# A change to a kernel

A Trainium2 kernel in raw Bass. Each change is traced through the code before it is run; then its result is given, and at the end why.

## The inputs

From the reference program:

~~~python
kernel_name = 'mk_cond_resid_d4_seqx_r2_0e01d8'
~~~

The reference program's inputs, by name, type and shape:

~~~text
x: float32 [128, 128, 512]
itok_B_0_7: int32 [128]
condB_deltat: float32 [128]
itok_B_0_63: int32 [128]
itok_B_0_8: int32 [128]
L0_cond_weight: float32 [8, 512, 512]
L0_cond_bias: float32 [8, 512]
L1_cond_amplitudes: float32 [64]
L1_cond_frequencies: float32 [64]
L2_cond_W: float32 [64, 512, 512]
L2_cond_b: float32 [64, 512]
L3_cond_W1: float32 [10, 512, 128]
L3_cond_b1: float32 [10, 128]
L3_cond_W2: float32 [10, 128, 512]
L3_cond_b2: float32 [10, 512]
L3_cond_gamma: float32 [10, 512]
L3_cond_beta: float32 [10, 512]
~~~

## The kernel

This version passes the check below.

~~~python
import concourse.bass as bass
from concourse import mybir
from contextlib import ExitStack
fp32 = mybir.dt.float32
fp32r = mybir.dt.float32r
i32 = mybir.dt.int32
ALU = mybir.AluOpType
ACT = mybir.ActivationFunctionType
LN_EPS = 1e-5
PI = 3.14159265358979
PI_BELOW = 3.1415925
TWO_PI = (6.28125, 1.9350051879882812e-3, 3.0199159819388e-7)
ROUND = 12582912.0
def conditioned_residual_stack(
    nc: bass.Bass,
    xT: bass.AP,
    subject: bass.AP,
    category: bass.AP,
    language: bass.AP,
    delta_t: bass.AP,
    W0T: bass.AP,
    b0: bass.AP,
    amp_tok: bass.AP,
    freq_tok: bass.AP,
    W2: bass.AP,
    b2: bass.AP,
    W1: bass.AP,
    b1T: bass.AP,
    Wup: bass.AP,
    bup: bass.AP,
    gamma: bass.AP,
    beta: bass.AP,
    out: bass.AP,
):
    B, P, C, N = xT.shape
    S, D = b0.shape
    K = b2.shape[0]
    L, A = b1T.shape[1], b1T.shape[0]
    U = 4
    SOON, LATER = 2 * U, B // 4
    YB = 4
    XB = 4
    LAST = B - 1
    WD = C * D
    ctx = ExitStack()
    with ctx:
        def sb(name, shape, dt=fp32):
            return ctx.enter_context(nc.sbuf_tensor(name, shape, dt))
        def pb(name, shape):
            return ctx.enter_context(nc.psum_tensor(name, shape, fp32))
        def sem(name):
            return ctx.enter_context(nc.semaphore(name))
        w1_sb = sb("w1_sb", [P, L * C * A])
        wup_sb = sb("wup_sb", [A, L * D])
        bup_sb = sb("bup_sb", [P, L * D])
        gamma_sb = sb("gamma_sb", [P, L * D])
        beta_sb = sb("beta_sb", [P, L * D])
        b1_sb = sb("b1_sb", [A, L])
        ident = sb("ident", [P, P])
        signed_swap = sb("signed_swap", [N, N])
        ids = sb("ids", [1, 5 * B], i32)
        cos1 = sb("cos1", [N, B])
        sin1 = sb("sin1", [N, B])
        eps = sb("eps", [N, 1])
        minus_half = sb("minus_half", [N, 1])
        w0_in = sb("w0_in", [P, WD])
        b0_in = sb("b0_in", [P, D])
        w0_hi = sb("w0_hi", [P, WD], fp32r)
        w0_lo = sb("w0_lo", [P, WD], fp32r)
        b0_sb = sb("b0_sb", [P, D])
        x_in = [sb(f"x_in{i}", [P, C * N]) for i in range(XB)]
        x_hi = sb("x_hi", [P, C * N], fp32r)
        x_lo = sb("x_lo", [P, C * N], fp32r)
        w2_in = [sb(f"w2_in{i}", [P, WD]) for i in range(2)]
        w2_hi = sb("w2_hi", [P, WD], fp32r)
        w2_lo = sb("w2_lo", [P, WD], fp32r)
        b2_in = [sb(f"b2_in{i}", [P, D]) for i in range(2)]
        x1 = sb("x1", [N, D])
        diag = sb("diag", [N, N])
        mix = sb("mix", [N, N])
        x2T_hi = sb("x2T_hi", [P, C * N], fp32r)
        x2T_lo = sb("x2T_lo", [P, C * N], fp32r)
        x3 = [sb(f"x3_{i}", [N, D]) for i in range(YB)]
        x3T = sb("x3T", [P, C * N])
        h = sb("h", [N, A])
        hT = sb("hT", [A, N])
        yb = [sb(f"yb{i}", [N, D]) for i in range(YB)]
        stats = sb("stats", [N, 6])
        mean_var = sb("mean_var", [N, 2])
        var_eps = sb("var_eps", [N, 1])
        rstd = sb("rstd", [N, 1])
        ps_l0 = pb("ps_l0", [N, D])
        ps_mix = pb("ps_mix", [P, C * N])
        ps_l2 = pb("ps_l2", [N, D])
        ps_x3T = pb("ps_x3T", [P, C * N])
        ps_h = pb("ps_h", [N, A])
        ps_hT = pb("ps_hT", [A, N])
        ps_up = pb("ps_up", [N, D])
        def column(n):
            return stats_cols[:, n:n + 1]
        stats_cols = sb("stats_cols", [P, 16])
        icols = stats_cols[:, 8:12].bitcast(i32)
        cols = stats_cols[:, 0:5]
        dt_col, amp_col, freq_col = (stats_cols[:, n:n + 1] for n in (5, 6, 7))
        key_col, rank = (stats_cols[:, n:n + 1] for n in (12, 13))
        irows = x3[0][:, 0:2 * B].bitcast(i32)
        place_row = x3[0][:, 2 * B:3 * B]
        subject_row = x3[0][:, 3 * B:4 * B]
        key_row = x3T[:, 0:B]
        compared = x3T[:, B:2 * B]
        same = x3T[:, 2 * B:3 * B]
        dt_wide = x3T[:, 3 * B:4 * B]
        onehot = h[:, :]
        ang, turns, angle_sin, angle_cos = (x1[:, n * B:(n + 1) * B] for n in range(4))
        dt_sb, power, sine, cosine = (x3[YB - 1][:, n * B:(n + 1) * B] for n in range(4))
        small_loaded = sem("small_loaded")
        w1_loaded = sem("w1_loaded")
        bup_loaded = sem("bup_loaded")
        wup_loaded = sem("wup_loaded")
        beta_loaded = sem("beta_loaded")
        gamma_loaded = sem("gamma_loaded")
        w0_loaded = sem("w0_loaded")
        x_loaded = [sem(f"x_loaded{i}") for i in range(XB)]
        w2_loaded = [sem(f"w2_loaded{i}") for i in range(2)]
        b2_loaded = [sem(f"b2_loaded{i}") for i in range(2)]
        out_stored = [sem(f"out_stored{i}") for i in range(YB)]
        zeroed = sem("zeroed")
        consts_made = sem("consts_made")
        places_made = sem("places_made")
        onehot_made = sem("onehot_made")
        sorted_done = sem("sorted_done")
        ids_made = sem("ids_made")
        dt_made = sem("dt_made")
        power_made = sem("power_made")
        chained = sem("chained")
        angles_reduced = sem("angles_reduced")
        trig_made = sem("trig_made")
        coef_made = sem("coef_made")
        w0_folded = sem("w0_folded")
        w0_hi_made = sem("w0_hi_made")
        w0_lo_made = sem("w0_lo_made")
        b0_made = sem("b0_made")
        x_hi_made = sem("x_hi_made")
        x_lo_made = sem("x_lo_made")
        l0_done = sem("l0_done")
        mix_done = sem("mix_done")
        l2_done = sem("l2_done")
        x3T_done = sem("x3T_done")
        h_done = sem("h_done")
        hT_done = sem("hT_done")
        up_done = sem("up_done")
        x1_made = sem("x1_made")
        diag_made = sem("diag_made")
        mix_made = sem("mix_made")
        x2T_hi_made = sem("x2T_hi_made")
        x2T_lo_made = sem("x2T_lo_made")
        w2_folded = sem("w2_folded")
        w2_hi_made = sem("w2_hi_made")
        w2_lo_made = sem("w2_lo_made")
        x3_made = sem("x3_made")
        x3T_made = sem("x3T_made")
        h_made = sem("h_made")
        hT_made = sem("hT_made")
        x3bias_made = sem("x3bias_made")
        x3beta_made = sem("x3beta_made")
        y_made = sem("y_made")
        stats_made = sem("stats_made")
        mean_made = sem("mean_made")
        var_eps_made = sem("var_eps_made")
        rstd_made = sem("rstd_made")
        scaled_made = sem("scaled_made")
        out_made = sem("out_made")
        block = ctx.enter_context(nc.Block())
        def sample_of(eng, s):
            return eng.value_load(ids[0:1, bass.ds(s, 1)], min_val=0, max_val=B - 1)
        def subject_of(eng, s):
            return eng.value_load(ids[0:1, bass.ds(B + s, 1)], min_val=0, max_val=S - 1)
        def category_of(eng, s):
            return eng.value_load(ids[0:1, bass.ds(2 * B + s, 1)], min_val=0, max_val=K - 1)
        def language_of(eng, s):
            return eng.value_load(ids[0:1, bass.ds(3 * B + s, 1)], min_val=0, max_val=L - 1)
        def is_first(eng, s):
            return eng.value_load(ids[0:1, bass.ds(4 * B + s, 1)], min_val=0, max_val=1)
        def diagonal_of(tile):
            return bass.AP(tile[:, :].tensor, 0, [[WD, P], [D + P, C], [1, P]])
        def loads_of(j, s, n):
            return (s - j) * (16 // n) + 16 * (j // n) + 16
        halves = (slice(0, WD // 2), slice(WD // 2, WD))
        def over_samples(step):
            def run(eng):
                for s in range(U):
                    step(s, s, s)
                with nc.Fori(U, B - 2 * U + 1, U, engines=[eng.engine]) as i:
                    for j in range(U):
                        step(i + j, U, j)
                for j in range(U):
                    step(B - U + j, B - U + j, j)
            return run
        @block.sync
        def _(sp):
            sp.dma_start(irows[:, B:2 * B], subject.partition_broadcast(P)).then_inc(small_loaded, 16)
            for n, ids_dram in enumerate((subject, category, language)):
                sp.dma_start(icols[:, n + 1:n + 2], ids_dram.rearrange("a b -> b a")).then_inc(small_loaded, 16)
            sp.dma_start(dt_col, delta_t.rearrange("a b -> b a")).then_inc(small_loaded, 16)
            sp.dma_start(amp_col, amp_tok).then_inc(small_loaded, 16)
            sp.dma_start(freq_col, freq_tok).then_inc(small_loaded, 16)
            sp.dma_start(w1_sb[:, :], W1.rearrange("p l c a -> p (l c a)")).then_inc(w1_loaded, 16)
            sp.dma_start(bup_sb[:, :], bup.rearrange("l d -> (l d)").partition_broadcast(P)).then_inc(bup_loaded, 16)
            sp.wait_ge(ids_made, 2)
            def load_w0(s, k):
                if k == 0:
                    sub = subject_of(sp, s)
                    sp.dma_start(w0_in[:, :], W0T[bass.ds(sub, 1)].rearrange("o p c d -> p (o c d)")).then_inc(w0_loaded, 16)
                    sp.dma_start(b0_in[:, :], b0[bass.ds(sub, 1)].rearrange("o d -> (o d)").partition_broadcast(P))\
                        .then_inc(w0_loaded, 16)
                    return
                sp.wait_ge(w0_lo_made, 2 * s)
                sp.wait_ge(b0_made, s)
                first = is_first(sp, s)
                sub = subject_of(sp, s)
                with sp.If(first):
                    sp.dma_start(w0_in[:, :], W0T[bass.ds(sub, 1)].rearrange("o p c d -> p (o c d)")).then_inc(w0_loaded, 16)
                    sp.dma_start(b0_in[:, :], b0[bass.ds(sub, 1)].rearrange("o d -> (o d)").partition_broadcast(P))\
                        .then_inc(w0_loaded, 16)
                with sp.Else():
                    sp.sem_inc(w0_loaded, 32)
            def load_x(s, k, j):
                if k >= XB:
                    sp.wait_ge(x_lo_made, s - XB + 1)
                sp.dma_start(x_in[j % XB][:, :], xT[bass.ds(sample_of(sp, s), 1)].rearrange("o p c n -> p (o c n)"))\
                    .then_inc(x_loaded[j % XB], 16)
            def load_w2(s, k, j):
                cat = category_of(sp, s)
                if k >= 2:
                    sp.wait_ge(w2_lo_made, 2 * s - 2)
                sp.dma_start(w2_in[j % 2][:, :], W2[bass.ds(cat, 1)].rearrange("o p c d -> p (o c d)"))\
                    .then_inc(w2_loaded[j % 2], 16)
            def load_b2(s, k, j):
                cat = category_of(sp, s)
                if k >= 2:
                    sp.wait_ge(x3_made, s - 1)
                sp.dma_start(b2_in[j % 2][:, :], b2[bass.ds(cat, 1)].rearrange("o d -> (o d)").partition_broadcast(P))\
                    .then_inc(b2_loaded[j % 2], 16)
            def store_out(s, j):
                sample = sample_of(sp, s)
                sp.wait_ge(out_made, s + 1)
                sp.dma_start(out[bass.ds(sample, 1)].rearrange("o n d -> n (o d)"), yb[j % YB][:, :])\
                    .then_inc(out_stored[j % YB], 16)
            load_x(0, 0, 0)
            load_w0(0, 0)
            load_w2(0, 0, 0)
            load_b2(0, 0, 0)
            load_x(1, 1, 1)
            load_w2(1, 1, 1)
            load_b2(1, 1, 1)
            load_x(2, 2, 2)
            load_w0(1, 1)
            sp.dma_start(beta_sb[:, :], beta.rearrange("l d -> (l d)").partition_broadcast(P)).then_inc(beta_loaded, 16)
            sp.dma_start(wup_sb[:, :], Wup.rearrange("p l d -> p (l d)")).then_inc(wup_loaded, 16)
            sp.dma_start(b1_sb[:, :], b1T).then_inc(wup_loaded, 16)
            load_x(3, 3, 3)
            load_w0(2, 2)
            sp.dma_start(gamma_sb[:, :], gamma.rearrange("l d -> (l d)").partition_broadcast(P)).then_inc(gamma_loaded, 16)
            def step(s, k, j):
                if k < LAST - 1:
                    load_w2(s + 2, k + 2, j + 2)
                if k >= 2:
                    store_out(s - 2, j - 2)
                if k < LAST - 1:
                    load_b2(s + 2, k + 2, j + 2)
                if k < LAST - 3:
                    load_x(s + 4, k + 4, j + 4)
                if k < LAST - 2:
                    load_w0(s + 3, k + 3)
            over_samples(step)(sp)
            for s in range(B - 2, B):
                store_out(s, s)
            for b in range(YB):
                sp.wait_ge(out_stored[b], 16 * (B // YB))
        @block.gpsimd
        def _(pool):
            pool.iota(icols[:, 0:1], pattern=[[0, 1]], base=0, channel_multiplier=1).then_inc(places_made, 1)
            pool.iota(irows[:, 0:B], pattern=[[1, B]], base=0, channel_multiplier=0).then_inc(places_made, 1)
            pool.memset(ident[:, :], 0.0).then_inc(zeroed, 1)
            pool.memset(signed_swap[:, :], 0.0).then_inc(zeroed, 1)
            pool.memset(minus_half[:, :], -0.5).then_inc(zeroed, 1)
            pool.memset(eps[:, :], LN_EPS).then_inc(zeroed, 1)
            pool.wait_ge(zeroed, 4)
            pool.affine_select(out=ident[:, :], in_=ident[:, :], compare_op=ALU.not_equal, fill=1.0,
                               base=0, pattern=[[-1, P]], channel_multiplier=1).then_inc(consts_made, 1)
            pairs = signed_swap[:, :].rearrange("p (f e) -> p e f", e=2)
            pool.affine_select(out=pairs[:, 1], in_=pairs[:, 1], compare_op=ALU.not_equal, fill=1.0,
                               base=0, pattern=[[-2, N // 2]], channel_multiplier=1).then_inc(consts_made, 1)
            pool.affine_select(out=pairs[:, 0], in_=pairs[:, 0], compare_op=ALU.not_equal, fill=-1.0,
                               base=-1, pattern=[[-2, N // 2]], channel_multiplier=1).then_inc(consts_made, 1)
            pool.wait_ge(dt_made, 1)
            for places in (slice(0, SOON), slice(SOON, LATER)):
                pool.tensor_tensor(power[:, places], amp_col.broadcast_to([N, places.stop - places.start]),
                                   dt_sb[:, places], ALU.pow).then_inc(power_made, 1)
            pool.wait_ge(consts_made, 3)
            def fold_w0(s, k):
                pool.wait_ge(w0_loaded, 32 * s + 32)
                if k == 0:
                    pool.tensor_tensor(diagonal_of(w0_in), diagonal_of(w0_in),
                                       ident[:, :].unsqueeze(1).broadcast_to([P, C, P]), ALU.add).then_inc(w0_folded, 1)
                    return
                first = is_first(pool, s)
                with pool.If(first):
                    pool.tensor_tensor(diagonal_of(w0_in), diagonal_of(w0_in),
                                       ident[:, :].unsqueeze(1).broadcast_to([P, C, P]), ALU.add).then_inc(w0_folded, 1)
                with pool.Else():
                    pool.sem_inc(w0_folded, 1)
            def fold_w2(s, k, j):
                pool.wait_ge(w2_loaded[j % 2], loads_of(j, s, 2))
                pool.tensor_tensor(diagonal_of(w2_in[j % 2]), diagonal_of(w2_in[j % 2]),
                                   ident[:, :].unsqueeze(1).broadcast_to([P, C, P]), ALU.add).then_inc(w2_folded, 1)
            def rest_of_x(s, k, j):
                pool.wait_ge(x_hi_made, s + 1)
                if k >= 1:
                    pool.wait_ge(l0_done, s)
                pool.tensor_tensor(x_lo[:, :], x_in[j % XB][:, :], x_hi[:, :].bitcast(fp32), ALU.subtract).then_inc(x_lo_made, 1)
            def inverse_deviation(s):
                pool.wait_ge(mean_made, s + 1)
                pool.tensor_tensor(var_eps[:, :], mean_var[:, 1:2], eps[:, :], ALU.add).then_inc(var_eps_made, 1)
                pool.wait_ge(var_eps_made, s + 1)
                pool.tensor_tensor(rstd[:, :], var_eps[:, :], minus_half[:, :], ALU.pow).then_inc(rstd_made, 1)
            pool.wait_ge(ids_made, 2)
            rest_of_x(0, 0, 0)
            fold_w0(0, 0)
            fold_w2(0, 0, 0)
            rest_of_x(1, 1, 1)
            fold_w0(1, 1)
            fold_w2(1, 1, 1)
            pool.tensor_tensor(power[:, LATER:], amp_col.broadcast_to([N, B - LATER]), dt_sb[:, LATER:], ALU.pow)\
                .then_inc(power_made, 1)
            pool.wait_ge(bup_loaded, 16)
            def step(s, k, j):
                def x_and_w2():
                    rest_of_x(s + 2, k + 2, j + 2)
                    fold_w2(s + 2, k + 2, j + 2)
                if k < LAST - 1:
                    fold_w0(s + 2, k + 2)
                if k < 2:
                    x_and_w2()
                lang = language_of(pool, s)
                if k >= YB:
                    pool.wait_ge(out_stored[j % YB], loads_of(j, s, YB) - 16)
                pool.wait_ge(x3_made, s + 1)
                pool.tensor_tensor(yb[j % YB][:, :], x3[j % YB][:, :], bup_sb[:, bass.ds(lang * D, D)], ALU.add)\
                    .then_inc(x3bias_made, 1)
                if k == 0:
                    pool.wait_ge(beta_loaded, 16)
                pool.wait_ge(x3T_done, s + 1)
                pool.wait_ge(x3bias_made, s + 1)
                pool.tensor_tensor(x3[j % YB][:, :], x3[j % YB][:, :], beta_sb[:, bass.ds(lang * D, D)], ALU.add)\
                    .then_inc(x3beta_made, 1)
                if 2 <= k < LAST - 1:
                    x_and_w2()
                if k >= 1:
                    inverse_deviation(s - 1)
            over_samples(step)(pool)
            inverse_deviation(LAST)
        @block.scalar
        def _(act):
            act.wait_ge(angles_reduced, 1)
            act.activation(sine, angle_sin, ACT.Sin).then_inc(trig_made, 1)
            act.wait_ge(angles_reduced, 2)
            act.activation(cosine, angle_cos, ACT.Sin).then_inc(trig_made, 1)
            act.wait_ge(coef_made, 2)
            act.wait_ge(consts_made, 3)
            def make_diag(s, k):
                if k >= 1:
                    act.wait_ge(mix_made, s)
                act.activation(diag[:, :], ident[:, :], ACT.Copy, scale=cos1[:, bass.ds(s, 1)])\
                    .then_inc(diag_made, 1)
            def round_x(s, k, j):
                act.wait_ge(x_loaded[j % XB], loads_of(j, s, XB))
                if k >= 1:
                    act.wait_ge(l0_done, s)
                act.activation(x_hi[:, :], x_in[j % XB][:, :], ACT.Copy).then_inc(x_hi_made, 1)
            def round_w0(s, k):
                act.wait_ge(w0_folded, s + 1)
                if k == 0:
                    for half in halves:
                        act.activation(w0_hi[:, half], w0_in[:, half], ACT.Copy).then_inc(w0_hi_made, 1)
                    return
                act.wait_ge(l0_done, s)
                first = is_first(act, s)
                with act.If(first):
                    for half in halves:
                        act.activation(w0_hi[:, half], w0_in[:, half], ACT.Copy).then_inc(w0_hi_made, 1)
                with act.Else():
                    act.sem_inc(w0_hi_made, 2)
            def round_w2(s, k, j, n):
                if n == 0:
                    act.wait_ge(w2_folded, s + 1)
                    if k >= 1:
                        act.wait_ge(l2_done, s)
                act.activation(w2_hi[:, halves[n]], w2_in[j % 2][:, halves[n]], ACT.Copy).then_inc(w2_hi_made, 1)
            def round_x2T(s, k):
                act.wait_ge(mix_done, s + 1)
                if k >= 1:
                    act.wait_ge(l2_done, s)
                act.activation(x2T_hi[:, :], ps_mix[:, :], ACT.Copy).then_inc(x2T_hi_made, 1)
            round_x(0, 0, 0)
            round_w0(0, 0)
            make_diag(0, 0)
            round_w2(0, 0, 0, 0)
            round_w2(0, 0, 0, 1)
            round_x(1, 1, 1)
            round_x2T(0, 0)
            round_w0(1, 1)
            make_diag(1, 1)
            act.wait_ge(wup_loaded, 32)
            def step(s, k, j):
                if k == U - 1:
                    act.wait_ge(coef_made, 4)
                if k < LAST:
                    round_w2(s + 1, k + 1, j + 1, 0)
                act.wait_ge(x3T_done, s + 1)
                if k >= 1:
                    act.wait_ge(h_done, s)
                act.activation(x3T[:, :], ps_x3T[:, :], ACT.Copy).then_inc(x3T_made, 1)
                if k < LAST:
                    round_w2(s + 1, k + 1, j + 1, 1)
                if k < LAST - 1:
                    round_x(s + 2, k + 2, j + 2)
                act.wait_ge(h_done, s + 1)
                if k >= 1:
                    act.wait_ge(hT_done, s)
                act.activation(h[:, :], ps_h[:, :], ACT.Copy).then_inc(h_made, 1)
                if k < LAST:
                    round_x2T(s + 1, k + 1)
                lang = language_of(act, s)
                act.wait_ge(hT_done, s + 1)
                if k >= 1:
                    act.wait_ge(up_done, s)
                act.activation(hT[:, :], ps_hT[:, :], ACT.Relu, bias=b1_sb[:, bass.ds(lang, 1)]).then_inc(hT_made, 1)
                if k < LAST - 1:
                    make_diag(s + 2, k + 2)
                    round_w0(s + 2, k + 2)
            over_samples(step)(act)
        @block.vector
        def _(dve):
            chain = [0]
            def link(ins):
                chain[0] += 1
                ins.then_inc(chained, 1)
                dve.wait_ge(chained, chain[0])
            dve.wait_ge(small_loaded, 16 * 7)
            dve.wait_ge(places_made, 2)
            link(dve.tensor_copy(cols[:, 0:4], icols[:, :]))
            link(dve.tensor_copy(place_row, irows[:, 0:B]))
            link(dve.tensor_copy(subject_row, irows[:, B:2 * B]))
            link(dve.scalar_tensor_tensor(out=key_row, in0=subject_row, scalar=float(B), in1=place_row,
                                          op0=ALU.mult, op1=ALU.add))
            link(dve.scalar_tensor_tensor(out=key_col, in0=cols[:, 1:2], scalar=float(B), in1=cols[:, 0:1],
                                          op0=ALU.mult, op1=ALU.add))
            link(dve.tensor_scalar(compared, key_row, key_col, None, ALU.is_lt))
            link(dve.tensor_reduce(rank, compared, mybir.AxisListType.X, ALU.add))
            dve.tensor_scalar(onehot, place_row, rank, None, ALU.is_equal).then_inc(onehot_made, 1)
            dve.tensor_copy(dt_wide, dt_col.broadcast_to([P, P])).then_inc(onehot_made, 1)
            link(dve.tensor_scalar(compared, place_row, cols[:, 0:1], None, ALU.is_lt))
            link(dve.tensor_scalar(same, subject_row, cols[:, 1:2], None, ALU.is_equal))
            link(dve.tensor_tensor(same, same, compared, ALU.mult))
            link(dve.tensor_reduce(rank, same, mybir.AxisListType.X, ALU.add))
            dve.tensor_scalar(cols[:, 4:5], rank, 0.0, None, ALU.is_equal).then_inc(onehot_made, 1)
            dve.wait_ge(sorted_done, 1)
            dve.tensor_copy(ids[:, 0:4 * B], ps_l0[0:1, :]).then_inc(ids_made, 1)
            dve.tensor_copy(ids[:, 4 * B:5 * B], ps_l2[0:1, 0:B]).then_inc(ids_made, 1)
            dve.tensor_copy(dt_sb, ps_mix[:, 0:B]).then_inc(dt_made, 1)
            dve.wait_ge(dt_made, 1)
            link(dve.tensor_scalar(ang, dt_sb, freq_col, None, ALU.mult))
            for red, shift in ((angle_sin, 0.0), (angle_cos, 0.25)):
                link(dve.tensor_scalar(turns, ang, 0.5 / PI, shift, ALU.mult, ALU.add))
                link(dve.tensor_scalar(turns, turns, ROUND, None, ALU.add))
                link(dve.tensor_scalar(turns, turns, ROUND, None, ALU.subtract))
                link(dve.scalar_tensor_tensor(out=red, in0=turns, scalar=-TWO_PI[0], in1=ang,
                                              op0=ALU.mult, op1=ALU.add))
                for part in TWO_PI[1:]:
                    link(dve.scalar_tensor_tensor(out=red, in0=turns, scalar=-part, in1=red,
                                                  op0=ALU.mult, op1=ALU.add))
                link(dve.tensor_scalar(red, red, shift * 2 * PI, None, ALU.add))
                dve.tensor_scalar(red, red, PI_BELOW, -PI_BELOW, ALU.min, ALU.max).then_inc(angles_reduced, 1)
            def coefficients(places):
                dve.tensor_tensor(sin1[:, places], power[:, places], sine[:, places], ALU.mult).then_inc(coef_made, 1)
                link(dve.tensor_tensor(cosine[:, places], power[:, places], cosine[:, places], ALU.mult))
                dve.tensor_scalar(cos1[:, places], cosine[:, places], 1.0, None, ALU.add).then_inc(coef_made, 1)
            dve.wait_ge(power_made, 1)
            dve.wait_ge(trig_made, 2)
            coefficients(slice(0, SOON))
            dve.wait_ge(coef_made, 2)
            dve.wait_ge(consts_made, 3)
            def make_mix(s, k):
                dve.wait_ge(diag_made, s + 1)
                if k >= 1:
                    dve.wait_ge(mix_done, s)
                dve.scalar_tensor_tensor(out=mix[:, :], in0=signed_swap[:, :], scalar=sin1[:, bass.ds(s, 1)],
                                         in1=diag[:, :], op0=ALU.mult, op1=ALU.add).then_inc(mix_made, 1)
            def split_w0():
                for half in halves:
                    dve.tensor_tensor(w0_lo[:, half], w0_in[:, half], w0_hi[:, half].bitcast(fp32),
                                      ALU.subtract).then_inc(w0_lo_made, 1)
                dve.tensor_copy(b0_sb[:, :], b0_in[:, :]).then_inc(b0_made, 1)
            def rest_of_w0(s, k):
                dve.wait_ge(w0_hi_made, 2 * s + 2)
                if k == 0:
                    split_w0()
                    return
                dve.wait_ge(l0_done, s)
                dve.wait_ge(x1_made, s)
                first = is_first(dve, s)
                with dve.If(first):
                    split_w0()
                with dve.Else():
                    dve.sem_inc(w0_lo_made, 2)
                    dve.sem_inc(b0_made, 1)
            def rest_of_w2(s, j, n):
                half = halves[n]
                dve.wait_ge(w2_hi_made, 2 * s + n + 1)
                dve.tensor_tensor(w2_lo[:, half], w2_in[j % 2][:, half], w2_hi[:, half].bitcast(fp32),
                                  ALU.subtract).then_inc(w2_lo_made, 1)
            def finish_l0(s, k):
                dve.wait_ge(b0_made, s + 1)
                dve.wait_ge(l0_done, s + 1)
                if k >= 1:
                    dve.wait_ge(mix_done, s)
                dve.tensor_tensor(x1[:, :], ps_l0[:, :], b0_sb[:, :], ALU.add).then_inc(x1_made, 1)
            def rest_of_x2T(s, k):
                dve.wait_ge(x2T_hi_made, s + 1)
                if k >= 1:
                    dve.wait_ge(l2_done, s)
                dve.tensor_tensor(x2T_lo[:, :], ps_mix[:, :], x2T_hi[:, :].bitcast(fp32), ALU.subtract)\
                    .then_inc(x2T_lo_made, 1)
            def finish_l2(s, k, j):
                dve.wait_ge(b2_loaded[j % 2], loads_of(j, s, 2))
                dve.wait_ge(l2_done, s + 1)
                dve.tensor_tensor(x3[j % YB][:, :], ps_l2[:, :], b2_in[j % 2][:, :], ALU.add).then_inc(x3_made, 1)
            def statistics(s, j):
                y = yb[j % YB]
                dve.wait_ge(up_done, s + 1)
                dve.wait_ge(x3bias_made, s + 1)
                dve.tensor_tensor(y[:, :], ps_up[:, :], y[:, :], ALU.add).then_inc(y_made, 1)
                dve.wait_ge(y_made, s + 1)
                dve.bn_stats(stats[:, :], y[:, :]).then_inc(stats_made, 1)
            def mean_and_variance(s):
                dve.wait_ge(coef_made, 2)
                dve.wait_ge(stats_made, s + 1)
                dve.bn_aggr(mean_var[:, :], stats[:, :]).then_inc(mean_made, 1)
            def centre(s, j):
                lang = language_of(dve, s)
                y = yb[j % YB]
                dve.wait_ge(mean_made, s + 1)
                dve.scalar_tensor_tensor(out=y[:, :], in0=y[:, :], scalar=mean_var[:, 0:1],
                                         in1=gamma_sb[:, bass.ds(lang * D, D)],
                                         op0=ALU.subtract, op1=ALU.mult).then_inc(scaled_made, 1)
            def finish_norm(s, j):
                y = yb[j % YB]
                dve.wait_ge(rstd_made, s + 1)
                dve.wait_ge(scaled_made, s + 1)
                dve.wait_ge(x3beta_made, s + 1)
                dve.scalar_tensor_tensor(out=y[:, :], in0=y[:, :], scalar=rstd[:, 0:1], in1=x3[j % YB][:, :],
                                         op0=ALU.mult, op1=ALU.add).then_inc(out_made, 1)
            rest_of_w0(0, 0)
            make_mix(0, 0)
            finish_l0(0, 0)
            rest_of_w2(0, 0, 0)
            rest_of_w2(0, 0, 1)
            rest_of_x2T(0, 0)
            rest_of_w0(1, 1)
            def step(s, k, j):
                if k == U - 1:
                    dve.wait_ge(power_made, 3)
                    coefficients(slice(SOON, B))
                    dve.wait_ge(coef_made, 4)
                finish_l2(s, k, j)
                if k == 2:
                    dve.wait_ge(gamma_loaded, 16)
                if k >= 2:
                    centre(s - 2, j - 2)
                if k < LAST:
                    make_mix(s + 1, k + 1)
                    rest_of_w2(s + 1, j + 1, 0)
                    finish_l0(s + 1, k + 1)
                    rest_of_w2(s + 1, j + 1, 1)
                if k >= 2:
                    finish_norm(s - 2, j - 2)
                if k < LAST:
                    rest_of_x2T(s + 1, k + 1)
                if k >= 1:
                    statistics(s - 1, j - 1)
                if k < LAST - 1:
                    rest_of_w0(s + 2, k + 2)
                if k >= 1:
                    mean_and_variance(s - 1)
            over_samples(step)(dve)
            centre(LAST - 1, LAST - 1)
            finish_norm(LAST - 1, LAST - 1)
            statistics(LAST, LAST)
            mean_and_variance(LAST)
            centre(LAST, LAST)
            finish_norm(LAST, LAST)
        @block.tensor
        def _(pe):
            pe.wait_ge(onehot_made, 3)
            for n in range(4):
                pe.matmul(ps_l0[0:1, n * B:(n + 1) * B], cols[:, n:n + 1], onehot, start=True, stop=True)
            pe.matmul(ps_l2[0:1, 0:B], cols[:, 4:5], onehot, start=True, stop=True)
            pe.matmul(ps_mix[:, 0:B], dt_wide, onehot, start=True, stop=True).then_inc(sorted_done, 1)
            pe.wait_ge(ids_made, 2)
            def l0(s, k, part):
                passes = [(x, w, c) for x, w in ((x_hi, w0_hi), (x_hi, w0_lo), (x_lo, w0_hi)) for c in range(C)]
                for n in range(part * 3 * C // 2, (part + 1) * 3 * C // 2):
                    x, w, c = passes[n]
                    if n == 0:
                        pe.wait_ge(x_hi_made, s + 1)
                        pe.wait_ge(w0_hi_made, 2 * s + 2)
                        if k >= 1:
                            pe.wait_ge(x1_made, s)
                    if n == C:
                        pe.wait_ge(w0_lo_made, 2 * s + 2)
                    if n == 2 * C:
                        pe.wait_ge(x_lo_made, s + 1)
                    mm = pe.matmul(ps_l0[:, :], x[:, c * N:(c + 1) * N], w[:, c * D:(c + 1) * D],
                                   start=(n == 0), stop=(n == 3 * C - 1))
                if part == 1:
                    mm.then_inc(l0_done, 1)
            def rotate(s, k):
                pe.wait_ge(x1_made, s + 1)
                pe.wait_ge(mix_made, s + 1)
                if k >= 1:
                    pe.wait_ge(x2T_lo_made, s)
                for c in range(C):
                    mm = pe.matmul(ps_mix[:, c * N:(c + 1) * N], x1[:, c * P:(c + 1) * P], mix[:, :],
                                   start=True, stop=True)
                mm.then_inc(mix_done, 1)
            def l2(s, k):
                pe.wait_ge(x2T_hi_made, s + 1)
                if k >= 1:
                    pe.wait_ge(x3_made, s)
                for n, (x, w) in enumerate(((x2T_hi, w2_hi), (x2T_hi, w2_lo), (x2T_lo, w2_hi))):
                    if n == 0:
                        pe.wait_ge(w2_hi_made, 2 * s + 2)
                    if n == 1:
                        pe.wait_ge(w2_lo_made, 2 * s + 2)
                    if n == 2:
                        pe.wait_ge(x2T_lo_made, s + 1)
                    for c in range(C):
                        mm = pe.matmul(ps_l2[:, :], x[:, c * N:(c + 1) * N], w[:, c * D:(c + 1) * D],
                                       start=(n == 0 and c == 0), stop=(n == 2 and c == C - 1))
                mm.then_inc(l2_done, 1)
            def transpose_x3(s, k, j):
                pe.wait_ge(x3_made, s + 1)
                if k >= 1:
                    pe.wait_ge(x3T_made, s)
                for c in range(C):
                    mm = pe.transpose(ps_x3T[:, c * N:(c + 1) * N], x3[j % YB][:, c * P:(c + 1) * P], ident[:, :])
                mm.then_inc(x3T_done, 1)
            def down(s, k):
                lang = language_of(pe, s)
                pe.wait_ge(x3T_made, s + 1)
                if k >= 1:
                    pe.wait_ge(h_made, s)
                for c in range(C):
                    mm = pe.matmul(ps_h[:, :], x3T[:, c * N:(c + 1) * N],
                                   w1_sb[:, bass.ds(lang * (C * A) + c * A, A)], start=(c == 0), stop=(c == C - 1))
                mm.then_inc(h_done, 1)
            def transpose_h(s, k):
                pe.wait_ge(h_made, s + 1)
                if k >= 1:
                    pe.wait_ge(hT_made, s)
                pe.transpose(ps_hT[:, :], h[:, :], ident[:, :]).then_inc(hT_done, 1)
            def up(s, k):
                lang = language_of(pe, s)
                pe.wait_ge(hT_made, s + 1)
                if k >= 1:
                    pe.wait_ge(y_made, s)
                pe.matmul(ps_up[:, :], hT[:, :], wup_sb[:, bass.ds(lang * D, D)], start=True, stop=True)\
                    .then_inc(up_done, 1)
            pe.wait_ge(dt_made, 1)
            pe.wait_ge(consts_made, 3)
            l0(0, 0, 0)
            l0(0, 0, 1)
            rotate(0, 0)
            l2(0, 0)
            def step(s, k, j):
                if k < LAST:
                    l0(s + 1, k + 1, 0)
                transpose_x3(s, k, j)
                if k < LAST:
                    l0(s + 1, k + 1, 1)
                if k == 0:
                    pe.wait_ge(w1_loaded, 16)
                down(s, k)
                if k < LAST:
                    rotate(s + 1, k + 1)
                transpose_h(s, k)
                if k == 1:
                    pe.wait_ge(wup_loaded, 32)
                if k >= 1:
                    up(s - 1, k - 1)
                if k < LAST:
                    l2(s + 1, k + 1)
            over_samples(step)(pe)
            up(LAST, LAST)
def kernel(**inputs):
    import numpy as _np
    import concourse.bacc as _bacc
    from concourse import mybir as _mybir
    from concourse.bass_utils import run_bass_kernel_spmd as _run
    a = {name: _np.asarray(v) for name, v in inputs.items()}
    x = a["x"]
    B, N, D = x.shape
    P = 128
    C = D // P
    def feature_major(w):
        n, _, cols = w.shape
        return w.reshape(n, C, P, cols).transpose(0, 2, 1, 3)
    arrays = {
        "xT": feature_major(x.transpose(0, 2, 1)),
        "subject": a["itok_B_0_7"].reshape(1, B),
        "category": a["itok_B_0_63"].reshape(1, B),
        "language": a["itok_B_0_8"].reshape(1, B),
        "delta_t": a["condB_deltat"].reshape(1, B),
        "W0T": feature_major(a["L0_cond_weight"].transpose(0, 2, 1)),
        "b0": a["L0_cond_bias"],
        "amp_tok": _np.repeat(a["L1_cond_amplitudes"], 2).reshape(N, 1),
        "freq_tok": _np.repeat(a["L1_cond_frequencies"], 2).reshape(N, 1),
        "W2": feature_major(a["L2_cond_W"]),
        "b2": a["L2_cond_b"],
        "W1": feature_major(a["L3_cond_W1"]).transpose(1, 0, 2, 3),
        "b1T": a["L3_cond_b1"].transpose(1, 0),
        "Wup": a["L3_cond_W2"].transpose(1, 0, 2),
        "bup": a["L3_cond_b2"],
        "gamma": a["L3_cond_gamma"],
        "beta": a["L3_cond_beta"],
    }
    nc = _bacc.Bacc("TRN2", target_bir_lowering=False, num_devices=1,
                     dynamic_dma_scratch_size=1024)
    args = []
    for name in arrays:
        arrays[name] = _np.ascontiguousarray(arrays[name])
        args.append(nc.dram_tensor(name, arrays[name].shape, _mybir.dt.from_np(arrays[name].dtype),
                                   kind="ExternalInput").ap())
    args.append(nc.dram_tensor("out", (B, N, D), fp32, kind="ExternalOutput").ap())
    conditioned_residual_stack(nc, *args)
    r = _run(nc, [arrays], core_ids=[0])
    return r.results[0]["out"]
~~~

## The check

Each version is built for the chip and then run in the instruction-level simulator with its race detector on. The run must end, and the outputs must be finite and agree with the reference within bounds. A version can fail by a data race, a semaphore race, a deadlock, NaN or inf, wrong values, a read of memory that it has not written, or a refusal by the build. The simulator fills memory that was never written with NaN and refuses most reads of bytes that still belong to an earlier tile.

## Change 1, to the kernel above

~~~diff
--- before.py
+++ after.py
@@ -58,7 +58,7 @@
         b1_sb = sb("b1_sb", [A, L])
         ident = sb("ident", [P, P])
         signed_swap = sb("signed_swap", [N, N])
-        ids = sb("ids", [1, 5 * B], i32)
+        ids = sb("ids", [1, 6 * B], i32)
         cos1 = sb("cos1", [N, B])
         sin1 = sb("sin1", [N, B])
         eps = sb("eps", [N, 1])
@@ -102,7 +102,7 @@
         icols = stats_cols[:, 8:12].bitcast(i32)
         cols = stats_cols[:, 0:5]
         dt_col, amp_col, freq_col = (stats_cols[:, n:n + 1] for n in (5, 6, 7))
-        key_col, rank = (stats_cols[:, n:n + 1] for n in (12, 13))
+        key_col, rank, earlier = (stats_cols[:, n:n + 1] for n in (12, 13, 14))
         irows = x3[0][:, 0:2 * B].bitcast(i32)
         place_row = x3[0][:, 2 * B:3 * B]
         subject_row = x3[0][:, 3 * B:4 * B]
@@ -111,6 +111,7 @@
         same = x3T[:, 2 * B:3 * B]
         dt_wide = x3T[:, 3 * B:4 * B]
         onehot = h[:, :]
+        reached = mix[:, :]
         ang, turns, angle_sin, angle_cos = (x1[:, n * B:(n + 1) * B] for n in range(4))
         dt_sb, power, sine, cosine = (x3[YB - 1][:, n * B:(n + 1) * B] for n in range(4))
         small_loaded = sem("small_loaded")
@@ -181,11 +182,14 @@
             return eng.value_load(ids[0:1, bass.ds(3 * B + s, 1)], min_val=0, max_val=L - 1)
         def is_first(eng, s):
             return eng.value_load(ids[0:1, bass.ds(4 * B + s, 1)], min_val=0, max_val=1)
+        def ordinal_of(eng, s):
+            return eng.value_load(ids[0:1, bass.ds(5 * B + s, 1)], min_val=1, max_val=S)
         def diagonal_of(tile):
             return bass.AP(tile[:, :].tensor, 0, [[WD, P], [D + P, C], [1, P]])
         def loads_of(j, s, n):
             return (s - j) * (16 // n) + 16 * (j // n) + 16
         halves = (slice(0, WD // 2), slice(WD // 2, WD))
+        row_halves = (slice(0, D // 2), slice(D // 2, D))
         def over_samples(step):
             def run(eng):
                 for s in range(U):
@@ -206,6 +210,8 @@
             sp.dma_start(freq_col, freq_tok).then_inc(small_loaded, 16)
             sp.dma_start(w1_sb[:, :], W1.rearrange("p l c a -> p (l c a)")).then_inc(w1_loaded, 16)
             sp.dma_start(bup_sb[:, :], bup.rearrange("l d -> (l d)").partition_broadcast(P)).then_inc(bup_loaded, 16)
+            sp.sem_inc(w0_lo_made, 2)
+            sp.sem_inc(b0_made, 1)
             sp.wait_ge(ids_made, 2)
             def load_w0(s, k):
                 if k == 0:
@@ -214,16 +220,15 @@
                     sp.dma_start(b0_in[:, :], b0[bass.ds(sub, 1)].rearrange("o d -> (o d)").partition_broadcast(P))\
                         .then_inc(w0_loaded, 16)
                     return
-                sp.wait_ge(w0_lo_made, 2 * s)
-                sp.wait_ge(b0_made, s)
                 first = is_first(sp, s)
                 sub = subject_of(sp, s)
+                ordinal = ordinal_of(sp, s)
                 with sp.If(first):
+                    sp.wait_ge(w0_lo_made, 2 * ordinal)
+                    sp.wait_ge(b0_made, ordinal)
                     sp.dma_start(w0_in[:, :], W0T[bass.ds(sub, 1)].rearrange("o p c d -> p (o c d)")).then_inc(w0_loaded, 16)
                     sp.dma_start(b0_in[:, :], b0[bass.ds(sub, 1)].rearrange("o d -> (o d)").partition_broadcast(P))\
                         .then_inc(w0_loaded, 16)
-                with sp.Else():
-                    sp.sem_inc(w0_loaded, 32)
             def load_x(s, k, j):
                 if k >= XB:
                     sp.wait_ge(x_lo_made, s - XB + 1)
@@ -299,17 +304,17 @@
                                    dt_sb[:, places], ALU.pow).then_inc(power_made, 1)
             pool.wait_ge(consts_made, 3)
             def fold_w0(s, k):
-                pool.wait_ge(w0_loaded, 32 * s + 32)
                 if k == 0:
+                    pool.wait_ge(w0_loaded, 32)
                     pool.tensor_tensor(diagonal_of(w0_in), diagonal_of(w0_in),
                                        ident[:, :].unsqueeze(1).broadcast_to([P, C, P]), ALU.add).then_inc(w0_folded, 1)
                     return
                 first = is_first(pool, s)
+                ordinal = ordinal_of(pool, s)
                 with pool.If(first):
+                    pool.wait_ge(w0_loaded, 32 * ordinal)
                     pool.tensor_tensor(diagonal_of(w0_in), diagonal_of(w0_in),
                                        ident[:, :].unsqueeze(1).broadcast_to([P, C, P]), ALU.add).then_inc(w0_folded, 1)
-                with pool.Else():
-                    pool.sem_inc(w0_folded, 1)
             def fold_w2(s, k, j):
                 pool.wait_ge(w2_loaded[j % 2], loads_of(j, s, 2))
                 pool.tensor_tensor(diagonal_of(w2_in[j % 2]), diagonal_of(w2_in[j % 2]),
@@ -379,18 +384,18 @@
                     act.wait_ge(l0_done, s)
                 act.activation(x_hi[:, :], x_in[j % XB][:, :], ACT.Copy).then_inc(x_hi_made, 1)
             def round_w0(s, k):
-                act.wait_ge(w0_folded, s + 1)
                 if k == 0:
+                    act.wait_ge(w0_folded, 1)
                     for half in halves:
                         act.activation(w0_hi[:, half], w0_in[:, half], ACT.Copy).then_inc(w0_hi_made, 1)
                     return
-                act.wait_ge(l0_done, s)
                 first = is_first(act, s)
+                ordinal = ordinal_of(act, s)
                 with act.If(first):
+                    act.wait_ge(w0_folded, ordinal)
+                    act.wait_ge(l0_done, s)
                     for half in halves:
                         act.activation(w0_hi[:, half], w0_in[:, half], ACT.Copy).then_inc(w0_hi_made, 1)
-                with act.Else():
-                    act.sem_inc(w0_hi_made, 2)
             def round_w2(s, k, j, n):
                 if n == 0:
                     act.wait_ge(w2_folded, s + 1)
@@ -398,10 +403,11 @@
                         act.wait_ge(l2_done, s)
                 act.activation(w2_hi[:, halves[n]], w2_in[j % 2][:, halves[n]], ACT.Copy).then_inc(w2_hi_made, 1)
             def round_x2T(s, k):
-                act.wait_ge(mix_done, s + 1)
-                if k >= 1:
-                    act.wait_ge(l2_done, s)
-                act.activation(x2T_hi[:, :], ps_mix[:, :], ACT.Copy).then_inc(x2T_hi_made, 1)
+                for n, half in enumerate(row_halves):
+                    act.wait_ge(mix_done, 2 * s + n + 1)
+                    if k >= 1 and n == 0:
+                        act.wait_ge(l2_done, s)
+                    act.activation(x2T_hi[:, half], ps_mix[:, half], ACT.Copy).then_inc(x2T_hi_made, 1)
             round_x(0, 0, 0)
             round_w0(0, 0)
             make_diag(0, 0)
@@ -460,14 +466,15 @@
             link(dve.tensor_reduce(rank, compared, mybir.AxisListType.X, ALU.add))
             dve.tensor_scalar(onehot, place_row, rank, None, ALU.is_equal).then_inc(onehot_made, 1)
             dve.tensor_copy(dt_wide, dt_col.broadcast_to([P, P])).then_inc(onehot_made, 1)
+            dve.tensor_scalar(reached, place_row, rank, None, ALU.is_ge).then_inc(onehot_made, 1)
             link(dve.tensor_scalar(compared, place_row, cols[:, 0:1], None, ALU.is_lt))
             link(dve.tensor_scalar(same, subject_row, cols[:, 1:2], None, ALU.is_equal))
             link(dve.tensor_tensor(same, same, compared, ALU.mult))
-            link(dve.tensor_reduce(rank, same, mybir.AxisListType.X, ALU.add))
-            dve.tensor_scalar(cols[:, 4:5], rank, 0.0, None, ALU.is_equal).then_inc(onehot_made, 1)
+            link(dve.tensor_reduce(earlier, same, mybir.AxisListType.X, ALU.add))
+            dve.tensor_scalar(cols[:, 4:5], earlier, 0.0, None, ALU.is_equal).then_inc(onehot_made, 1)
             dve.wait_ge(sorted_done, 1)
             dve.tensor_copy(ids[:, 0:4 * B], ps_l0[0:1, :]).then_inc(ids_made, 1)
-            dve.tensor_copy(ids[:, 4 * B:5 * B], ps_l2[0:1, 0:B]).then_inc(ids_made, 1)
+            dve.tensor_copy(ids[:, 4 * B:6 * B], ps_l2[0:1, 0:2 * B]).then_inc(ids_made, 1)
             dve.tensor_copy(dt_sb, ps_mix[:, 0:B]).then_inc(dt_made, 1)
             dve.wait_ge(dt_made, 1)
             link(dve.tensor_scalar(ang, dt_sb, freq_col, None, ALU.mult))
@@ -494,7 +501,7 @@
             def make_mix(s, k):
                 dve.wait_ge(diag_made, s + 1)
                 if k >= 1:
-                    dve.wait_ge(mix_done, s)
+                    dve.wait_ge(mix_done, 2 * s)
                 dve.scalar_tensor_tensor(out=mix[:, :], in0=signed_swap[:, :], scalar=sin1[:, bass.ds(s, 1)],
                                          in1=diag[:, :], op0=ALU.mult, op1=ALU.add).then_inc(mix_made, 1)
             def split_w0():
@@ -503,31 +510,29 @@
                                       ALU.subtract).then_inc(w0_lo_made, 1)
                 dve.tensor_copy(b0_sb[:, :], b0_in[:, :]).then_inc(b0_made, 1)
             def rest_of_w0(s, k):
-                dve.wait_ge(w0_hi_made, 2 * s + 2)
                 if k == 0:
+                    dve.wait_ge(w0_hi_made, 2)
                     split_w0()
                     return
-                dve.wait_ge(l0_done, s)
-                dve.wait_ge(x1_made, s)
                 first = is_first(dve, s)
+                ordinal = ordinal_of(dve, s)
                 with dve.If(first):
+                    dve.wait_ge(l0_done, s)
+                    dve.wait_ge(w0_hi_made, 2 * ordinal)
                     split_w0()
-                with dve.Else():
-                    dve.sem_inc(w0_lo_made, 2)
-                    dve.sem_inc(b0_made, 1)
             def rest_of_w2(s, j, n):
                 half = halves[n]
                 dve.wait_ge(w2_hi_made, 2 * s + n + 1)
                 dve.tensor_tensor(w2_lo[:, half], w2_in[j % 2][:, half], w2_hi[:, half].bitcast(fp32),
                                   ALU.subtract).then_inc(w2_lo_made, 1)
             def finish_l0(s, k):
-                dve.wait_ge(b0_made, s + 1)
                 dve.wait_ge(l0_done, s + 1)
                 if k >= 1:
-                    dve.wait_ge(mix_done, s)
-                dve.tensor_tensor(x1[:, :], ps_l0[:, :], b0_sb[:, :], ALU.add).then_inc(x1_made, 1)
+                    dve.wait_ge(mix_done, 2 * s)
+                for half in row_halves:
+                    dve.tensor_tensor(x1[:, half], ps_l0[:, half], b0_sb[:, half], ALU.add).then_inc(x1_made, 1)
             def rest_of_x2T(s, k):
-                dve.wait_ge(x2T_hi_made, s + 1)
+                dve.wait_ge(x2T_hi_made, 2 * s + 2)
                 if k >= 1:
                     dve.wait_ge(l2_done, s)
                 dve.tensor_tensor(x2T_lo[:, :], ps_mix[:, :], x2T_hi[:, :].bitcast(fp32), ALU.subtract)\
@@ -602,23 +607,26 @@
             finish_norm(LAST, LAST)
         @block.tensor
         def _(pe):
-            pe.wait_ge(onehot_made, 3)
+            pe.wait_ge(onehot_made, 4)
             for n in range(4):
                 pe.matmul(ps_l0[0:1, n * B:(n + 1) * B], cols[:, n:n + 1], onehot, start=True, stop=True)
             pe.matmul(ps_l2[0:1, 0:B], cols[:, 4:5], onehot, start=True, stop=True)
+            pe.matmul(ps_l2[0:1, B:2 * B], cols[:, 4:5], reached, start=True, stop=True)
             pe.matmul(ps_mix[:, 0:B], dt_wide, onehot, start=True, stop=True).then_inc(sorted_done, 1)
             pe.wait_ge(ids_made, 2)
             def l0(s, k, part):
+                ordinal = ordinal_of(pe, s) if part == 0 else None
                 passes = [(x, w, c) for x, w in ((x_hi, w0_hi), (x_hi, w0_lo), (x_lo, w0_hi)) for c in range(C)]
                 for n in range(part * 3 * C // 2, (part + 1) * 3 * C // 2):
                     x, w, c = passes[n]
                     if n == 0:
                         pe.wait_ge(x_hi_made, s + 1)
-                        pe.wait_ge(w0_hi_made, 2 * s + 2)
+                        pe.wait_ge(w0_hi_made, 2 * ordinal)
                         if k >= 1:
-                            pe.wait_ge(x1_made, s)
+                            pe.wait_ge(x1_made, 2 * s)
                     if n == C:
-                        pe.wait_ge(w0_lo_made, 2 * s + 2)
+                        pe.wait_ge(w0_lo_made, 2 * ordinal + 2)
+                        pe.wait_ge(b0_made, ordinal + 1)
                     if n == 2 * C:
                         pe.wait_ge(x_lo_made, s + 1)
                     mm = pe.matmul(ps_l0[:, :], x[:, c * N:(c + 1) * N], w[:, c * D:(c + 1) * D],
@@ -626,16 +634,17 @@
                 if part == 1:
                     mm.then_inc(l0_done, 1)
             def rotate(s, k):
-                pe.wait_ge(x1_made, s + 1)
                 pe.wait_ge(mix_made, s + 1)
                 if k >= 1:
                     pe.wait_ge(x2T_lo_made, s)
                 for c in range(C):
+                    if c in (0, C // 2):
+                        pe.wait_ge(x1_made, 2 * s + 1 + c // (C // 2))
                     mm = pe.matmul(ps_mix[:, c * N:(c + 1) * N], x1[:, c * P:(c + 1) * P], mix[:, :],
                                    start=True, stop=True)
-                mm.then_inc(mix_done, 1)
+                    if c in (C // 2 - 1, C - 1):
+                        mm.then_inc(mix_done, 1)
             def l2(s, k):
-                pe.wait_ge(x2T_hi_made, s + 1)
                 if k >= 1:
                     pe.wait_ge(x3_made, s)
                 for n, (x, w) in enumerate(((x2T_hi, w2_hi), (x2T_hi, w2_lo), (x2T_lo, w2_hi))):
@@ -646,6 +655,8 @@
                     if n == 2:
                         pe.wait_ge(x2T_lo_made, s + 1)
                     for c in range(C):
+                        if n == 0 and c in (0, C // 2):
+                            pe.wait_ge(x2T_hi_made, 2 * s + 1 + c // (C // 2))
                         mm = pe.matmul(ps_l2[:, :], x[:, c * N:(c + 1) * N], w[:, c * D:(c + 1) * D],
                                        start=(n == 0 and c == 0), stop=(n == 2 and c == C - 1))
                 mm.then_inc(l2_done, 1)
~~~

### Trace

1. Hunks in order.
- `ids` grows to 6B; `earlier` takes column 14 of `stats_cols`; `reached` aliases `mix`; `ordinal_of` and `row_halves` are new.
- SP pre-increments `w0_lo_made` by 2 and `b0_made` by 1.
- `load_w0`, `fold_w0`, `round_w0`, `rest_of_w0`: waits move inside `If(first)` and count by ordinal; the `Else` increments go; `wait_ge(x1_made, s)` leaves `rest_of_w0`.
- `round_x2T`: two halves of `ps_mix`, `mix_done` and `x2T_hi_made` count 2 per sample.
- DVE prologue: writes `reached`, `earlier`; copies `ps_l2[0:1, 0:2B]` to `ids`.
- `finish_l0`: loses `wait_ge(b0_made, s + 1)`, writes `x1` in halves.
- PE: `onehot_made` 4, a second matmul into `ps_l2`, ordinal waits in `l0`, split waits and increments in `rotate` and `l2`.

2. Shapes. `onehot = h[:, :]` is [N, A] and is written from `place_row` of width B; `ps_l0[0:1, :]` fills 4B entries, so D = 4B. `dt_wide` is [P, P] and B wide, so B = 128, D = 512, C = 4, N = 128. `ps_mix` is [128, 512] fp32: 2048 bytes a partition, one 2 KiB bank. `reached` is [128, 128], matching `place_row`. `row_halves` are columns 0:256 and 256:512.

3. Ordinal. `reached[p, f] = (f >= rank[p])`; the matmul with `cols[:, 4:5]` counts the first-of-subject samples at sorted place ≤ f. That is 1 at place 0 and at most S. `rank` was written through `link` before the read, and the later reduce now goes to `earlier`, so `rank` is not overwritten under the new reader. `onehot_made` gets four increments: `onehot`, `dt_wide`, `reached`, `cols[:, 4:5]`; PE waits for 4. The second `start=True` matmul in `ps_l2` clears bits, not data, so columns 0:128 keep the flags. `mix` is next written by `make_mix(0, 0)`, behind DVE's `wait_ge(sorted_done, 1)`, which sits on the last prologue matmul.

4. Pre-increments. SP issues both before `wait_ge(ids_made, 2)`. After subject o is split, `w0_lo_made` = 2 + 2o and `b0_made` = 1 + o. The load of subject o waits for 2o and o, that is, for the split of o−1. PE waits for 2o + 2 and o + 1, the split of o. Can PE's wait for 4 be met without SP's +2? Not before subject 2 is split, and that needs SP's later DMA. DVE's increments follow `w0_hi_made`, which follows the W0 DMA that SP issues after its `sem_inc`. The counts agree and are ordered.

5. W0 chain with ordinals. `w0_loaded` = 32o after subject o's two DMAs; subject o+1's DMAs are held by the split of o, so 32o means both landed. `w0_folded` = o, `w0_hi_made` = 2o. `round_w0` overwrites `w0_hi` behind `l0_done >= s`; DVE's read of the old `w0_hi` is covered through load and fold. With n == C = 4 inside part 0 (n = 0..5), `ordinal` is defined where used.

6. Deadlock at a change of subject? SP's `load_w0(s + 3)` needs the split of the previous subject, whose first sample is at most s+2, split in DVE step s or earlier. SP step s has issued `load_w2(s + 2)`, `load_b2(s + 2)` and `load_x(s + 4)` by then; DVE step s needs only loads up to s+1. These waits are no stronger than the old `2 * s` waits, so no new cycle forms.

7. `b0_sb` read. `finish_l0` waits `l0_done >= s + 1`, and PE passed `b0_made >= ordinal + 1` at n = 4 before the matmul that increments `l0_done`. The write is ordered before the read through PE.

8. `b0_sb` overwrite. `rest_of_w0(s + 2)` copies into `b0_sb`, read by `finish_l0(s + 1)` earlier in the same DVE step, and `wait_ge(x1_made, s)` is gone. Does another wait cover it? Between them, `rest_of_x2T(s + 1)` waits `x2T_hi_made >= 2(s+1) + 2`, which follows `mix_done`, which follows PE's wait on both `x1_made` increments of s+1. In the prologue `rest_of_x2T(0, 0)` likewise precedes `rest_of_w0(1, 1)`. Covered in every step with k < LAST − 1.

9. `x1` and `ps_l0`. For s = 0, `x1_made` goes 1, 2; `rotate` waits 1 at c = 0 (columns 0:128, first half) and 2 at c = 2 (columns 256:384). Next `l0` waits `2 * s`, both reads of `ps_l0` done. `finish_l0` and `make_mix` wait `mix_done >= 2s`, all four matmuls of the previous rotate. For s = 127 the values are 255, 256 and 254. Consistent.

10. `x2T_hi`. `l2` waits 2s+1 at c = 0 and 2s+2 at c = 2; chunks 0, 1 are columns 0:256. ACT's first half waits `l2_done >= s` before overwriting; the second half follows that wait on the same engine. `rest_of_x2T` waits 2s+2, so DVE reads `ps_mix` after both ACT reads. The next rotate waits `x2T_lo_made >= s`.

11. `ps_mix` within one rotate. For s = 0: PE writes c = 0 (0:128), c = 1 (128:256) with `then_inc(mix_done, 1)`, giving 1. PE then does `wait_ge(x1_made, 2)` and writes c = 2 (256:384) and c = 3 (384:512), giving 2. ACT does `wait_ge(mix_done, 1)` and reads `ps_mix[:, 0:256]` on all 128 partitions. Is that read ordered against matmuls c = 2 and 3? Between c = 1 and c = 2 PE waits only on `x1_made`, a DVE count that does not depend on ACT's read; nothing makes c = 2 wait on `x2T_hi_made`. ACT waits only for 1, not for 2. So neither side waits for the other.

12. Same bank? By step 2 the whole tile is one bank, and both accesses span all four quadrants. The Trainium skill, "PSUM — Partial Sum Buffer", states that two engines on the same bank and quadrant collide even on disjoint columns, that the hardware does not arbitrate, and that guards go by bank, not address. The old code waited for all four matmuls before any read. Here ACT's read of columns 0:256 and PE's writes of 256:512 are unordered, from `round_x2T(0, 0)` against `rotate(0, 0)` on, and again for every sample: at s = 64 the wait is 129 while c = 2, 3 bring 130.

13. Other banks. `ps_l0` halves are both read by DVE after `l0_done`; `ps_l2` in the prologue is read after `sorted_done`. SBUF grows by 512 bytes for `ids`.

14. Weighing. The ordinal counts, the pre-increments and the removed waits close in steps 3 to 10. The one open fault is the unordered ACT read and PE write of the single `ps_mix` bank, missing on every schedule and first met at sample 0. The forecast is a data race of the PSUM bank kind.

Verdict before the run: it fails with a data race (chance of passing: 22 in 100).

### Result

The version failed with a data race.

~~~text
PsumBankConflict: PSUM bank conflict (core 0): Activation READ(ps_mix) and the earlier PE WRITE(ps_mix) both use PSUM bank 1, partitions 0-31, and nothing orders them: the earlier instruction is PE instruction #23 and engine Activation is only synchronized with PE instructions through #21.
Prior Instruction I-4260 :  PE Matmult out=[dt.float32@ps_mix_set+384:[[512, 128], [1, 128]]] in=[dt.float32@mix_set:[[128, 128], [1, 128]], dt.float32@x1_set+384:[[512, 128], [1, 128]]] start_tensor_calc=True stop_tensor_calc=True tile_size=(128, 128) tile_position=(0, 0)  update:S[mix_done]++1
Current Instruction I-2280 : ACT Activation wait:S[mix_done]>=1 out=[dt.float32r@x2T_hi_set:[[512, 128], [1, 256]]] in=[dt.float32@ps_mix_set:[[512, 128], [1, 256]], 0, 1, 0] func=ActivationFunctionType.Copy  update:S[x2T_hi_made]++1
~~~

## Why change 1 failed

Another version passed the same check. Against the failing version:

~~~diff
--- before.py
+++ after.py
@@ -403,10 +403,10 @@
                         act.wait_ge(l2_done, s)
                 act.activation(w2_hi[:, halves[n]], w2_in[j % 2][:, halves[n]], ACT.Copy).then_inc(w2_hi_made, 1)
             def round_x2T(s, k):
-                for n, half in enumerate(row_halves):
-                    act.wait_ge(mix_done, 2 * s + n + 1)
-                    if k >= 1 and n == 0:
-                        act.wait_ge(l2_done, s)
+                act.wait_ge(mix_done, s + 1)
+                if k >= 1:
+                    act.wait_ge(l2_done, s)
+                for half in row_halves:
                     act.activation(x2T_hi[:, half], ps_mix[:, half], ACT.Copy).then_inc(x2T_hi_made, 1)
             round_x(0, 0, 0)
             round_w0(0, 0)
@@ -501,7 +501,7 @@
             def make_mix(s, k):
                 dve.wait_ge(diag_made, s + 1)
                 if k >= 1:
-                    dve.wait_ge(mix_done, 2 * s)
+                    dve.wait_ge(mix_done, s)
                 dve.scalar_tensor_tensor(out=mix[:, :], in0=signed_swap[:, :], scalar=sin1[:, bass.ds(s, 1)],
                                          in1=diag[:, :], op0=ALU.mult, op1=ALU.add).then_inc(mix_made, 1)
             def split_w0():
@@ -528,7 +528,7 @@
             def finish_l0(s, k):
                 dve.wait_ge(l0_done, s + 1)
                 if k >= 1:
-                    dve.wait_ge(mix_done, 2 * s)
+                    dve.wait_ge(mix_done, s)
                 for half in row_halves:
                     dve.tensor_tensor(x1[:, half], ps_l0[:, half], b0_sb[:, half], ALU.add).then_inc(x1_made, 1)
             def rest_of_x2T(s, k):
@@ -642,8 +642,7 @@
                         pe.wait_ge(x1_made, 2 * s + 1 + c // (C // 2))
                     mm = pe.matmul(ps_mix[:, c * N:(c + 1) * N], x1[:, c * P:(c + 1) * P], mix[:, :],
                                    start=True, stop=True)
-                    if c in (C // 2 - 1, C - 1):
-                        mm.then_inc(mix_done, 1)
+                mm.then_inc(mix_done, 1)
             def l2(s, k):
                 if k >= 1:
                     pe.wait_ge(x3_made, s)
~~~

`ps_mix` is [128, 512] fp32, 2048 bytes a partition, one bank. The change signals half-way through `rotate`: `if c in (C // 2 - 1, C - 1): mm.then_inc(mix_done, 1)`, while `round_x2T` waits `act.wait_ge(mix_done, 2 * s + n + 1)`. For s = 0, matmul c = 1 raises `mix_done` to 1, and I-2280 (`wait:S[mix_done]>=1`) reads columns 0:256. I-4260 is c = 3, writing `ps_mix_set+384`. ACT is synchronized only through #21, two PE instructions before #23, and PE does not wait on that read before c = 2 and c = 3.

The rule is in the message and in the Trainium skill, "PSUM — Partial Sum Buffer": two engines on one bank and quadrant collide even on disjoint columns. The two agree. In the original kernel one increment after the loop held the read behind all four matmuls.

The repair restores `mm.then_inc(mix_done, 1)` after the loop and `act.wait_ge(mix_done, s + 1)` ahead of both halves. That is a cure: the same page states that matmuls complete in program order, so both reads follow all four writes. A chip is harmed too whenever the accesses overlap, with `PSUM_COLLISION` and mostly wrong data for the reader (not run).

The trace in hindsight. Steps 11 and 12 decided it. Step 11 found that ACT waits for `mix_done` 1 while c = 2 and c = 3 are still unordered against its read; step 12 placed all of `ps_mix` in one bank. The message names c = 3 against the first-half read at sample 0, as step 12 placed it. One clause of step 6 is false: DVE step s does not need only loads up to s+1, since its `rest_of_w0(s + 2)` needs the W0 load of s+2 when that sample is the first of its subject. SP issues that load before its step s, so the step's conclusion stands. Step 2 inferred B = 128, D = 512 and C = 4 from tile widths; the message's row of 512 and offset 384 agree. The passing version keeps the ordinal waits, the pre-increments and the removed waits of steps 3 to 8, so the simulator does not object to them; on a chip they are not run.

To carry over. When a change adds an early semaphore increment so that a reader can start on part of a PSUM tile, work out in bytes whether the part read and the part still being written share a 2 KiB bank and quadrant. If they do, the reader must be ordered against every remaining matmul into that bank and quadrant.
